# A change to a kernel

A Trainium2 kernel in raw Bass. Each change is traced through the code before it is run; then its result is given, and at the end why.

## The inputs

From the reference program:

~~~python
kernel_name = 'mk_decoder_postln_d1_seqx_r4_98a34b'
~~~

The reference program's inputs, by name, type and shape:

~~~text
x: float32 [4, 512, 256]
ctx_1024: float32 [4, 512, 256]
L0_attn_w_in: float32 [128, 256]
L0_attn_w_out: float32 [256, 128]
L0_attn_w_gate: float32 [256, 256]
L0_attn_b_gate: float32 [256]
L0_attn_log_decay: float32 [64]
L0_attn_frequency: float32 [64]
L0_attn_coupling: float32 [4, 16, 16]
L0_attn_w_mlp1: float32 [1024, 256]
L0_attn_b_mlp1: float32 [1024]
L0_attn_w_mlp2: float32 [256, 1024]
L0_attn_b_mlp2: float32 [256]
L0_attn_ln1_g: float32 [256]
L0_attn_ln1_b: float32 [256]
L0_attn_ln2_g: float32 [256]
L0_attn_ln2_b: float32 [256]
L0_xattn_wq_w: float32 [256, 256]
L0_xattn_wq_b: float32 [256]
L0_xattn_wk_w: float32 [256, 256]
L0_xattn_wk_b: float32 [256]
L0_xattn_wv_w: float32 [256, 256]
L0_xattn_wv_b: float32 [256]
L0_xattn_wo_w: float32 [256, 256]
L0_xattn_wo_b: float32 [256]
L0_ffn_Wr: float32 [48, 256]
L0_ffn_W1: float32 [48, 4, 256, 256]
L0_ffn_b1: float32 [48, 4, 256]
L0_ffn_W2: float32 [48, 4, 256, 64]
L0_ffn_b2: float32 [48, 4, 64]
~~~

## The kernel

This version passes the check below. Parts that the changes do not touch are left out, as marked.

~~~python
from contextlib import ExitStack
import numpy as np
import concourse.bass as bass
from concourse import mybir
F32 = mybir.dt.float32
BF16 = mybir.dt.bfloat16
U32 = mybir.dt.uint32
I32 = mybir.dt.int32
ALU = mybir.AluOpType
ACT = mybir.ActivationFunctionType
AX = mybir.AxisListType
P = 128
B, T, D = 4, 512, 256
# ... lines 14 to 24 left out
NPC = 3
NPR = 6
SK = NPR * HD
SX = SK + GH * NPC
# ... lines 29 to 32 left out
E, S = 48, 4
# ... lines 34 to 37 left out
RING = 6
# ... lines 39 to 83 left out
    def __init__(self, sem, per, unit=1):
# ... lines 85 to 89 left out
def build(nc, x, ctx_in, w_in, w_gate, w_out, coupling, w_mlp1, w_mlp2, w_q, w_kv, w_o, w_r,
# ... lines 91 to 93 left out
    b2_rows = nc.dram_tensor("b2_rows", (NP, NPC, 2, D), BF16, kind="Internal").ap()
    pieces = nc.dram_tensor("pieces", (2, NPC, KT, P, T), BF16, kind="Internal").ap()
    stack = ExitStack()
    with stack:
        def sb(name, shape, dt=F32):
            return stack.enter_context(nc.sbuf_tensor(name, shape, dt))
        def sem(name):
            return stack.enter_context(nc.semaphore(name))
# ... lines 102 to 104 left out
        def bank(n, k=1):
            return PS[:, n * 512:(n + k) * 512]
        X = sb("X", [P, B * TT, D])
        Y = sb("Y", [P, B * TT, D])
# ... lines 109 to 129 left out
        nst = sb("nst", [P, 2, TT, GH, NPC], BF16)
# ... lines 131 to 143 left out
        wi_s = carve(KT * P).rearrange("p (k n) -> p k n", k=KT)
        wg_s = carve(KT * D).rearrange("p (k n) -> p k n", k=KT)
        wc_s = carve(D)
        wout_s = carve(D)
        hid = carve(MT * T).rearrange("p (k n) -> p k n", k=MT)
        mlp_end = used[0]
        cb_s = carve(P)
        decay = carve(T)
        rot = carve(T)
        rot2 = carve(T)
        ysc = carve(T)
        yc = carve(T)
        ys = carve(T)
        xT1 = carve(KT * T).rearrange("p (k n) -> p k n", k=KT)
        gz = carve(TT * D).rearrange("p (t n) -> p t n", t=TT)
        hg = carve(TT * D).rearrange("p (t n) -> p t n", t=TT)
        ph_i = carve(C).bitcast(I32)
        ph = carve(C)
        mag = carve(1)
        early_sin = carve(1)
        xn1 = carve(TT * D).rearrange("p (t n) -> p t n", t=TT)
        used[0] = 0
        KTs = carve(NH * T // 2).bitcast(BF16).rearrange("p (h n) -> p h n", h=NH)
        QTs = carve(NH * T // 2).bitcast(BF16).rearrange("p (h n) -> p h n", h=NH)
        pbs = carve(2 * GH * T)
        pb = [pbs[:, n * GH * T:(n + 1) * GH * T].rearrange("p (h n) -> p h n", h=GH)
              for n in range(2)]
        oTs = carve(T)
        assert used[0] >= mlp_end
        aT = carve(KT * T).rearrange("p (k n) -> p k n", k=KT)
        Vb = carve(TT * NH * VW).rearrange("p (t h v) -> p t h v", t=TT, h=NH)
        prepared = used[0]
        kp = carve(NPC * KT * T // 2).bitcast(BF16).rearrange("p (c k n) -> p c k n", c=NPC, k=KT)
        kr = carve(KT * T).rearrange("p (k n) -> p k n", k=KT)
        cTs = [carve(KT * T).rearrange("p (k n) -> p k n", k=KT) for _ in range(2)]
        over = ring_a[:, 0, :]
        qp = over[:, 0:NPC * KT * T // 2].bitcast(BF16)\
            .rearrange("p (c k n) -> p c k n", c=NPC, k=KT)
        qr = over[:, NPC * KT * T // 2:NPC * KT * T // 2 + KT * T]\
            .rearrange("p (k n) -> p k n", k=KT)
        x2b = over[:, W1C:W1C + TT * D].rearrange("p (t n) -> p t n", t=TT)
        yr = Y[:, :, :].rearrange("p a d -> p (a d)")
        otok = yr[:, 1024:2048].rearrange("p (t n) -> p t n", t=TT)
        oT2 = yr[:, 2048:3072].rearrange("p (k n) -> p k n", k=KT)
        xs = yr[:, 3072:4096].rearrange("p (t n) -> p t n", t=TT)
        x2T = aT
        assert NPC * KT * T // 2 + KT * T <= W1C
        used[0] = 0
        slot = [ring_a[:, n, :] for n in range(3)] + [A[:, prepared:prepared + W1C + W2C]]
        slot += [carve(W1C + W2C) for _ in range(3)]
        assert used[0] <= prepared <= ARENA - W1C - W2C
        w1_of = [w[:, 0:W1C].rearrange("p (e k n) -> p e k n", e=2, k=KT) for w in slot]
        w2_of = [w[:, W1C:].rearrange("p (e s m k) -> p e s m k", e=2, s=S, m=M2 // P)
                 for w in slot]
        apart_sums = [slot[n][:, 0:B * TT * D].rearrange("p (a d) -> p a d", d=D)
                      for n in (RING - 1, 0)]
        chosen = [slot[1][:, n * B * T // 2:(n + 1) * B * T // 2].bitcast(BF16)
                  .rearrange("p (a m) -> p a m", m=P) for n in range(KEPT)]
        kept = [slot[1][:, (2 + n) * B * T // 2:(2 + n) * B * T // 2 + NPC * D // 2].bitcast(BF16)
                .rearrange("p (c d) -> p c d", c=NPC) for n in range(KEPT)]
        x_flat = X[:, :, :].rearrange("p a d -> p (a d)")
        LG2 = yr[:, 0:1024]
        top_v = yr[:, 1024:1088]
        top_i = yr[:, 1088:1152].bitcast(U32)
        top_f = yr[:, 1152:1216]
        pick = yr[:, 1216:1280]
        sel_v = yr[:, 1280:1344]
        sel_i = yr[:, 1344:1408]
        far_v = yr[:, 1408:1472]
        near_v = yr[:, 1536:1600]
        far_i = yr[:, 1472:1536]
        smx = yr[:, 1792:1800]
        wcol = yr[:, 1800:1824]
        icol = yr[:, 1824:1848].bitcast(U32)
        jcol = yr[:, 1848:1872].bitcast(U32)
        icf = yr[:, 1872:1896]
        jcf = yr[:, 1896:1920]
# ... lines 221 to 232 stand in the diff
        flat = [m[:, :, :].rearrange("p k n -> p (k n)") for m in (wkv_s, wq_s, wo_s)] + [row]
        free = [(m, a) for m in flat for a in range(0, m.shape[1], D)]
        def reuse():
            m, a = free.pop(0)
            return m[:, a:a + D]
        xg = [reuse() for _ in range(RING)]
        xgT = x_flat[:, 3584:3840].rearrange("p (k n) -> p k n", k=KT)
        ye = [reuse() for _ in range(RING)]
        small = reuse()
        sidx = [small[:, RING + n:RING + n + 1].bitcast(U32) for n in range(RING)]
        fstats = small[:, 128:128 + B * TT * 6].rearrange("p (a n) -> p a n", n=6)
        fmv = small[:, 32:32 + B * TT * 2].rearrange("p (a n) -> p a n", n=2)
        fve = small[:, 64:64 + B * TT]
        frstd = small[:, 80:80 + B * TT]
        fshift = small[:, 96:96 + B * TT]
        w_vec = sem("w_vec")
        w_in_s = sem("w_in_s")
        w_mix = sem("w_mix")
        w_gate_s = sem("w_gate_s")
        rows_in = sem("rows_in")
        w_mlp = sem("w_mlp")
        w_att = sem("w_att")
        consts = sem("consts")
        setup = sem("setup")
        trig = sem("trig")
        wc_mm = sem("wc_mm")
        x_in = signal("x_in", 1, 16)
        ln1 = signal("ln1", 2 * TT + TT)
        rs1 = signal("rs1", 2)
        xt1 = signal("xt1", 1)
        xe1 = signal("xe1", 2)
        beta = signal("beta", 2)
        rots = signal("rots", 6)
        gpre = signal("gpre", 1)
        gact = signal("gact", 1)
        yrot = signal("yrot", 4)
        hmm = signal("hmm", 1)
        hgs = signal("hgs", 1)
        res = signal("res", 3)
        ln2 = signal("ln2", 3 * TT)
        rs2 = signal("rs2", 2)
        xt2 = signal("xt2", 1)
        xe2 = signal("xe2", 2)
        m1 = signal("m1", MT)
        silu = signal("silu", MT)
        m2 = signal("m2", 1)
        ln3 = signal("ln3", 1 + 3 * TT)
        rs3 = signal("rs3", 2)
        c_in = [signal(f"c_in{n}", 1, 16) for n in range(2)]
        xs_in = signal("xs_in", 1, 16)
        xob = signal("xob", 1)
        xtp = signal("xtp", KT)
        xte = signal("xte", KT)
        kpr = signal("kpr", KT)
        qpr = signal("qpr", KT)
        ksa = signal("ksa", KT + 1)
        ksd = signal("ksd", KT + 1)
        qsa = signal("qsa", KT + 1)
        qsd = signal("qsd", KT + 1)
        k_out = signal("k_out", 1, 16)
        q_out = signal("q_out", 1, 16)
        kq_in = [signal(f"kq_in{g}", NRD, 16) for g in range(NG)]
        ones = sem("ones")
        owns = sem("owns")
        vpr = signal("vpr", 2)
        vev = signal("vev", 2)
        smm = signal("smm", NG * NSH)
        mxs = signal("mxs", NG * NSH)
        mneg = signal("mneg", NG * 4)
        ntp = signal("ntp", NG)
        nte = signal("nte", NG * 2)
        stm = signal("stm", NG * NSH)
        exq = signal("exq", NG * NSH)
        msk = signal("msk", NG * TT)
        pvs = signal("pvs", NG * TT)
        oev = signal("oev", NG)
        otp = signal("otp", NG)
        odv = signal("odv", NG * 2)
        o2t = signal("o2t", KT)
        o2e = signal("o2e", KT)
        omm = signal("omm", 2)
        ln4 = signal("ln4", 2 + 3 * TT)
        rs4 = signal("rs4", 2)
        x2t = signal("x2t", KT)
        x2e = signal("x2e", KT)
        lgm = signal("lgm", 1)
        lge = signal("lge", 1)
        x2o = signal("x2o", 2, 16)
        zsum = sem("zsum")
        b1_in = sem("b1_in")
        topk = sem("topk")
        wexp = sem("wexp")
        far_in = sem("far_in")
        icm = sem("icm")
        w1_ring = [signal(f"w1_ring{n}", 1, 16) for n in range(RING + 1)]
        w2_ring = [signal(f"w2_ring{n}", 1, 16) for n in range(RING + 1)]
        b_ring = [signal(f"b_ring{n}", 1, 16) for n in range(RING)]
        six = signal("six", 1)
        gathered = [sem(f"gathered{n}") for n in range(RING)]
        scattered = [sem(f"scattered{n}") for n in range(2)]
        apart_in = [sem(f"apart_in{n}") for n in range(B)]
        joined = sem("joined")
        places_in = sem("places_in")
        hot = sem("hot")
        xgt = signal("xgt", 1)
        xge = signal("xge", 1)
        h1m = signal("h1m", 2)
        hea = signal("hea", 1)
        hed = signal("hed", 1)
        htm = signal("htm", 2)
        hbs = signal("hbs", 2)
        gel = signal("gel", 2)
        y2m = signal("y2m", 1)
        yws = signal("yws", 2)
        ycut = sem("ycut")
        home1_in = [sem(f"home1_in{n}") for n in range(B)]
        fin_in = [sem(f"fin_in{n}") for n in range(B)]
        fsum = sem("fsum")
        three = sem("three")
        fjoin = sem("fjoin")
        flast = sem("flast")
        fnorm = sem("fnorm")
        fstat = sem("fstat")
        fvar = sem("fvar")
        froot = sem("froot")
        fout = sem("fout")
        stored = sem("stored")
        vset = sem("vset")
        pool_held = sem("pool_held")
        dve_held = sem("dve_held")
# ... lines 363 to 368 stand in the diff
        def final_sum(b, t):
            at = bank(SUMS_IN[b][t // 2])
            return at[:, (t % 2) * D:(t % 2 + 1) * D]
            return bank(b - 1, 2).rearrange("p (t d) -> p t d", d=D)
        def logit_rows(b):
            return slice(64, P) if isinstance(b, int) and b >= 2 else slice(0, 64)
        def chain(p):
            return (p % 2, p // 2) if p < APART else (0, p - APART // 2)
        x_v = x.rearrange("b (t p) d -> b p t d", p=P)
        ctx_v = ctx_in.rearrange("b (k p) t -> b p k t", p=P)
        pieces_v = [pieces[n].rearrange("c k p t -> p c k t") for n in range(2)]
        out_v = out.rearrange("b (t p) d -> p (b t) d", p=P)
        x2_v = x2_rows.rearrange("(p b t) d -> b p t d", p=P, b=B)
        sums_v = sums.rearrange("(a p b t) d -> a b p t d", p=P, b=B, a=4)
        sums_all = sums.rearrange("(a p n) d -> a p n d", p=P, a=4)
        def wide(ap, n):
            return ap.unsqueeze(1).to_broadcast([ap.shape[0], n, ap.shape[1]])
        spare_banks = [5, 7]
        score_banks, exp_banks = (0, 1, 2), (3, 4)
        def spare(k):
            return bank(spare_banks[k % 2])
        def slots(b, do, first=False, last=False):
            for g in range(NG):
                prev = (b, g - 1) if g > 0 else None if first else (b - 1, NG - 1)
                then = (b, g + 1) if g + 1 < NG else None if last else (b + 1, 0)
                for j in range(TT):
                    steps = [], [], [], []
                    for n, names in enumerate(TASKS.get((g, j), ())):
                        steps[n].extend((name, b + ahead, k) for name, k, ahead in names
                                        if not (first and ahead < 0 or last and ahead > 0
                                                or last and name == "logits"))
                    do(b, g, j, prev, then, *steps)
        early = [(name, 0, k) for name in ("query_in", "key") for k in range(KT)]
        middle = [("split_k", 0, 0), ("query", 0, 0), ("query", 0, 1), ("split_q", 0, 0)]
        late = [(name, 0, k) for *_, name, k, ahead in IN_TIME if name == "value" and ahead > 0]
        finish = [(name, B - 1, k) for *_, name, k, ahead in IN_TIME if ahead < 0]
        halves = (slice(0, NK), slice(NK, P)), (slice(NK, P), slice(0, NK))
        block = stack.enter_context(nc.Block())
        @block.sync
        def _(sp):
            sp.sem_inc(x_in.s, 16)
            sp.dma_start(X[:, 0:TT, :], x_v[0]).then_inc(x_in.s, 16)
            sp.dma_start(wi_s, w_in.rearrange("(k p) n -> p k n", p=P)).then_inc(w_in_s, 16)
            sp.dma_start(wg_s, w_gate.rearrange("(k p) n -> p k n", p=P)).then_inc(w_gate_s, 16)
            sp.wait_ge(x_in.s, x_in.now(0, 1))
            sp.dma_start(X[:, TT:2 * TT, :], x_v[1]).then_inc(x_in.s, 16)
            sp.dma_start(wm1_s, w_mlp1.rearrange("(k p) n -> p k n", p=P)).then_inc(w_mlp, 16)
            sp.dma_start(wm2_s, w_mlp2.rearrange("(k p) n -> p k n", p=P)).then_inc(w_mlp, 16)
            with sp.Fori(2, B) as b:
                sp.wait_ge(x_in.s, x_in.before(b, 1))
                sp.dma_start(X[:, bass.ts(b, TT), :], x_v[b]).then_inc(x_in.s, 16)
            sp.dma_start(row[:, R_M2:RCOLS], rows[:, R_M2:].to_broadcast([P, RCOLS - R_M2]))\
                .then_inc(rows_in, 16)
            sp.dma_start(wkv_s[:], w_kv.rearrange("(k p) n -> p k n", p=P)).then_inc(w_att, 16)
            sp.dma_start(wq_s[:], w_q.rearrange("(k p) n -> p k n", p=P)).then_inc(w_att, 16)
            sp.dma_start(wo_s[:], w_o.rearrange("(k p) n -> p k n", p=P)).then_inc(w_att, 16)
            sp.dma_start(wr_s[:], w_r.rearrange("(k p) n -> p k n", p=P)).then_inc(w_att, 16)
            sp.wait_ge(x_in.s, x_in.now(B - 1, 1))
            sp.wait_ge(rows_in, 16)
            sp.wait_ge(w_mlp, 32)
            sp.wait_ge(w_att, 64)
            def weights(u, p, first=True, second=True):
                if first:
                    sp.dma_start(slot[u][:, 0:W1C], experts[p][:, 0:W1C])\
                        .then_inc(w1_ring[u].s, 16)
                if second:
                    sp.dma_start(slot[u][:, W1C:], experts[p][:, W1C:])\
                        .then_inc(w2_ring[u].s, 16)
            sp.dma_start(b2_f, b2.rearrange("p e d -> (p e) d")).then_inc(b2_in, 16)
            for u in (1, 2):
                weights(u, u)
            sp.wait_ge(consts, CONSTS)
            for a in range(1, 4):
                sp.dma_start(sums_all[a], wide(zrow[:], B * TT)).then_inc(zsum, 16)
            for g in c_in:
                sp.sem_inc(g.s, 16)
            sp.sem_inc(xs_in.s, 16)
# ... lines 446 to 453 left out
                sp.dma_start(cTs[b % 2], ctx_v[b]).then_inc(c_in[b % 2].s, 16)
            def tokens_in(b):
                sp.wait_ge(xtp.s, xtp.before(b, KT))
                sp.dma_start(xs, X[:, bass.ts(b, TT), :]).then_inc(xs_in.s, 16)
            def key_out(b):
                sp.wait_ge(ksd.s, ksd.now(b, KT + 1))
                sp.dma_start(pieces_v[0], kp).then_inc(k_out.s, 16)
            def query_out(b):
                sp.wait_ge(qsd.s, qsd.now(b, KT + 1))
                sp.dma_start(pieces_v[1], qp).then_inc(q_out.s, 16)
            def pieces_in(b, g, n, dst, runs, landed):
                heads = slice(GH * g, GH * g + GH)
                at = GH * (g % 2)
                if g == 0:
                    sp.wait_ge(landed.s, landed.now(b, 1))
                for r, c in enumerate(runs):
                    part = pieces[n, c, g // 2].rearrange("(d h) t -> d h t", d=HD)[:, at:at + GH, :]\
                        .rearrange("d h t -> d (h t)")
                    sp.dma_start(dst[HD * r:HD * r + HD, heads, :].rearrange("p h t -> p (h t)"),
                                 part).then_inc(kq_in[g].s, 16)
            def keys_in(b, g):
                sp.wait_ge(stm.s, stm.before(b, (g + 1) * NSH))
                pieces_in(b, g, 0, KTs, K_PIECES, k_out)
            def queries_in(b, g):
                sp.wait_ge(stm.s, stm.before(b, (g + 1) * NSH))
                pieces_in(b, g, 1, QTs, Q_PIECES, q_out)
            def outputs(b):
                sp.wait_ge(ln4.s, ln4.now(b, 2 + 3 * TT))
                sp.dma_start(x2_v[b], x2b).then_inc(x2o.s, 16)
                sp.dma_start(sums_v[0, b], x2b).then_inc(x2o.s, 16)
            sp.wait_ge(ln2.s, ln2.now(B - 1, 3 * TT))
            sp.wait_ge(res.s, res.now(B - 1, 3))
            tokens_in(0)
            context_in(0)
            sp.wait_ge(b2_split, 2 * NPC - 1)
            for c in range(NPC):
                sp.dma_start(b2_rows[:, c], b2_p[:, c, :]).then_inc(b2_out, 16)
            key_out(0)
            context_in(1)
            tokens_in(1)
            sp.wait_ge(b2_out, 16 * NPC)
            sp.wait_ge(m1.s, m1.now(B - 1, MT))
            keys_in(0, 0)
            query_out(0)
            queries_in(0, 0)
            keys_in(0, 1)
            queries_in(0, 1)
            sp.wait_ge(m2.s, m2.now(B - 1, 1))
            for g in (2, 3):
                keys_in(0, g)
                queries_in(0, g)
            for b in range(B - 1):
                for g in kq_in:
                    sp.wait_ge(g.s, g.now(b, NRD))
                query_out(b + 1)
                key_out(b + 1)
                if b + 2 < B:
                    tokens_in(b + 2)
                    context_in(b + 2)
                for g in (0, 1):
                    keys_in(b + 1, g)
                    queries_in(b + 1, g)
                if b > 0:
                    outputs(b - 1)
                for g in (2, 3):
                    keys_in(b + 1, g)
                    queries_in(b + 1, g)
            weights(0, 0, second=False)
            sp.wait_ge(vpr.s, vpr.now(B - 1, 2))
            weights(3, 3)
            outputs(B - 2)
            outputs(B - 1)
            for g in w1_ring + w2_ring + b_ring:
                sp.sem_inc(g.s, 16)
            sp.wait_ge(lge.s, lge.now(B - 1, 1))
            sp.dma_start(b1_s, b1).then_inc(b1_in, 16)
            sp.wait_ge(x2o.s, x2o.now(B - 1, 2))
            sp.wait_ge(x2t.s, x2t.now(B - 1, KT))
# ... lines 532 to 537 stand in the diff
                for u in ring:
                    sp.wait_ge(h1m.s, h1m.now((r - 1) * RING + u, 2))
                    weights(u, r * RING + u, second=False)
                    sp.wait_ge(y2m.s, y2m.now((r - 1) * RING + u, 1))
                    weights(u, r * RING + u, first=False)
                    sp.dma_start(b2_s[u], b2_rows[r * RING + u].rearrange("c e d -> (c e) d")).then_inc(b_ring[u].s, 16)
            with sp.Fori(1, NP // RING - 1) as r:
                refill(r, range(RING))
            refill(NP // RING - 1, range(RING - 1))
            sp.wait_ge(y2m.s, y2m.now(NP - RING - 1, 1))
            sp.dma_start(b2_s[RING - 1],
                         b2_rows[NP - 1].rearrange("c e d -> (c e) d")).then_inc(b_ring[RING - 1].s, 16)
            sp.wait_ge(scattered[1], 16 * APART // 2)
            for b in range(B):
                tiles = slice(b * TT, (b + 1) * TT)
                sp.wait_ge(y2m.s, y2m.now(NP - RING + b, 1))
                sp.dma_start(apart_sums[0][:, tiles, :], sums_v[2, b]).then_inc(apart_in[b], 16)
                sp.wait_ge(h1m.s, h1m.now(NP - RING + b + 2, 2))
                sp.dma_start(apart_sums[1][:, tiles, :], sums_v[3, b]).then_inc(apart_in[b], 16)
            sp.wait_ge(y2m.s, y2m.now(NP - 1, 1))
            sp.wait_ge(scattered[0], 16 * (NP - KEPT - APART // 2))
            for b in range(B):
                if b == 1:
                    sp.wait_ge(yws.s, NP + 2)
                sp.dma_start(Y[:, b * TT:(b + 1) * TT, :], sums_v[1, b]).then_inc(home1_in[b], 16)
                sp.dma_start(X[:, b * TT:(b + 1) * TT, :], sums_v[0, b]).then_inc(fin_in[b], 16)
            for b in range(B - 1):
                sp.wait_ge(fout, (b + 1) * TT)
                sp.dma_start(out_v[:, b * TT:(b + 1) * TT, :], X[:, b * TT:(b + 1) * TT, :])\
                    .then_inc(stored, 16)
            sp.wait_ge(fnorm, 2)
            sp.dma_start(out_v[:, B * TT - 2:B * TT, :], X[:, B * TT - 2:B * TT, :])\
                .then_inc(stored, 16)
            sp.wait_ge(stored, 16 * (B + 1))
        @block.gpsimd
        def _(pool):
            for g in (rs1, res, rs2, rs3):
                pool.sem_inc(g.s, g.per)
            pool.sem_inc(yrot.s, yrot.per + 1)
            step = [0]
            def const(ins):
                step[0] += 1
                ins.then_inc(consts, 1)
            def settle():
                pool.wait_ge(consts, step[0])
            const(pool.memset(ident[:], 0.0))
            const(pool.memset(identb[:], 0.0))
            const(pool.memset(causal[:], 0.0))
            const(pool.memset(mhalf[:], -0.5))
            const(pool.memset(zrow[:], 0.0))
            const(pool.memset(decay, 1.0))
            const(pool.iota(ph_i, pattern=[[1, C]], base=0, channel_multiplier=0))
            settle()
            for m in (ident, identb):
                const(pool.affine_select(out=m[:], in_=m[:], compare_op=ALU.not_equal, fill=1.0,
                                         base=0, pattern=[[-1, P]], channel_multiplier=1))
            const(pool.affine_select(out=causal[:], in_=causal[:],
                                     compare_op=ALU.is_ge, fill=NEG, base=0,
                                     pattern=[[-1, P]], channel_multiplier=1))
            settle()
            const(pool.memset(decay.rearrange("p (n c) -> p n c", c=C)[:, :, C - 1:C], 0.0))
            def root(norm, rs, b, k):
                pool.wait_ge(norm.s, norm.now(b, k))
                pool.sem_inc(pool_held, 1)
                pool.tensor_scalar(ve[:], mv[:, :, 1], EPS, None, ALU.add).then_inc(rs.s, 1)
                pool.wait_ge(rs.s, rs.now(b, 1))
                pool.tensor_tensor(rstd[:], ve[:], mhalf[:], ALU.pow).then_inc(rs.s, 1)
            def rotated(b):
                pool.wait_ge(rots.s, rots.now(b, 6))
                pool.wait_ge(hmm.s, hmm.before(b, 1))
                y3 = ysc.rearrange("p (n c) -> p n c", c=C)
                pool.tensor_tensor(yc.rearrange("p (n c) -> p n c", c=C), y3,
                                   wide(cos_t[:], NCH), ALU.mult).then_inc(yrot.s, 1)
            def ahead(b):
                xb, yb = X[:, bass.ts(b, TT), :], Y[:, bass.ts(b, TT), :]
                pool.wait_ge(ln2.s, ln2.now(b, 3 * TT))
                pool.sem_inc(pool_held, 1)
                pool.tensor_tensor(xb, xb, yb, ALU.add).then_inc(res.s, 1)
                pool.wait_ge(res.s, res.now(b, 2))
                pool.wait_ge(rows_in, 16)
                pool.sem_inc(pool_held, 1)
                pool.tensor_tensor(xb, xb, wide(row[:, R_M2:R_M2 + D], TT), ALU.add)\
                    .then_inc(res.s, 1)
            def recurrence(b, then=True):
                rotated(b)
                if then:
                    root(ln1, rs1, b + 1, 2 * TT)
                root(ln2, rs2, b, 2 * TT)
                ahead(b)
            root(ln1, rs1, 0, 2 * TT)
            root(ln1, rs1, 1, 2 * TT)
            root(ln2, rs2, 0, 2 * TT)
            ahead(0)
            with pool.Fori(0, B - 2) as b:
                recurrence(b + 1)
                root(ln3, rs3, b, 1 + 2 * TT)
            recurrence(B - 1, then=False)
            root(ln3, rs3, B - 2, 1 + 2 * TT)
            pool.wait_ge(b2_in, 16)
            for c in range(NPC):
                pool.tensor_copy(b2_p[:, c, :], b2_f).then_inc(b2_split, 1)
                pool.wait_ge(b2_split, 2 * c + 1)
                if c + 1 < NPC:
                    pool.tensor_tensor(b2_f, b2_f, b2_p[:, c, :], ALU.subtract)\
                        .then_inc(b2_split, 1)
                    pool.wait_ge(b2_split, 2 * c + 2)
            pool.wait_ge(hmm.s, hmm.now(B - 1, 1))
            pool.memset(Vb, 0.0).then_inc(vset, 1)
            pool.wait_ge(vset, 1)
            pool.memset(Vb[:, :, :, HD:HD + 1], 1.0).then_inc(vset, 1)
            pool.wait_ge(vset, 2)
            pool.wait_ge(owns, 1)
            pool.wait_ge(m1.s, m1.now(B - 1, MT))
            for g in range(NG):
                if g == 2:
                    pool.wait_ge(m2.s, m2.now(B - 1, 1))
                pool.tensor_copy(KTs[SK:SX, GH * g:GH * g + GH, :],
                                 own[SK:SX, :].unsqueeze(2).to_broadcast([SX - SK, GH, T]))\
                    .then_inc(ones, 1)
            pool.wait_ge(ones, NG)
            root(ln3, rs3, B - 1, 1 + 2 * TT)
            pool.wait_ge(rs3.s, rs3.now(B - 1, 2))
            for g in (xob, msk, rs4):
                pool.sem_inc(g.s, g.per)
            def with_bias(b):
                xb = X[:, bass.ts(b, TT), :]
                pool.wait_ge(xs_in.s, xs_in.now(b, 1))
                pool.sem_inc(pool_held, 1)
                pool.tensor_tensor(xb, xb, wide(row[:, R_O:R_O + D], TT), ALU.add)\
                    .then_inc(xob.s, 1)
            def pool_slot(b, g, j, prev, then, *steps):
                pool.wait_ge(exq.s, exq.now(b, g * NSH + FIRST[j] + len(SHARED[j])))
                pool.sem_inc(pool_held, 1)
                pool.affine_select(out=pb[j % 2][:, :, 0:P], in_=pb[j % 2][:, :, 0:P],
                                   compare_op=ALU.is_ge, fill=0.0, base=0,
                                   pattern=[[0, GH], [1, P]], channel_multiplier=-1)\
                    .then_inc(msk.s, 1)
                for name, c, k in steps[0] + steps[1] + steps[2] + steps[3]:
                    if name == "bias":
                        with_bias(c)
                    elif name == "stats":
                        root(ln4, rs4, c, 2 + 2 * TT)
            slots(0, pool_slot, first=True)
            for b in range(1, B - 1):
                slots(b, pool_slot)
            slots(B - 1, pool_slot, last=True)
            root(ln4, rs4, B - 1, 2 + 2 * TT)
# ... lines 685 to 690 stand in the diff
            for c in range(NPC):
                pool.wait_ge(offs, 3 + c)
                pool.affine_select(out=pair_of, in_=pair_of, compare_op=ALU.not_equal, fill=1.0,
                                   base=-2 * c, pattern=[[-1, 2], [0, CAP]],
                                   channel_multiplier=1).then_inc(offs, 1)
            lo = slice(0, 64)
            pool.wait_ge(topk, VALUES)
            pool.tensor_copy(near_v[lo, :], top_v[64:P, ::-1]).then_inc(far_in, 1)
            pool.wait_ge(topk, ROWS)
            pool.wait_ge(zsum, 48)
            pool.wait_ge(x2o.s, x2o.now(B - 1, 2))
            def gather(p, u, again=False):
                if again:
                    pool.wait_ge(xgt.s, xgt.now(p - RING, 1))
                    pool.sem_inc(pool_held, 1)
                pool.indirect_dma_start(
                    xg[u], None, x2_rows,
                    bass.IndirectOffsetOnAxis(ap=icol[:, p:p + 1], axis=0))\
                    .then_inc(gathered[u], 16)
            def rows_of(p, u):
                pool.tensor_copy(sidx[u % RING], jcol[:, bass.ds(p, 1)]).then_inc(six.s, 1)
            def scatter(p, u):
                pool.wait_ge(six.s, six.now(p, 1))
                pool.sem_inc(pool_held, 1)
                home, ahead = chain(p)
                if ahead > 0:
                    pool.wait_ge(scattered[home], 16 * ahead)
                pool.wait_ge(yws.s, p + 3)
                pool.sem_inc(pool_held, 1)
                pool.indirect_dma_start(
                    sums, bass.IndirectOffsetOnAxis(ap=sidx[u], axis=0), ye[u], None,
                    compute_op=ALU.add).then_inc(scattered[home], 16)
            for p in range(RING):
                gather(p, p)
            pool.wait_ge(topk, TOPK)
            rows_of(0, 0)
            pool.iota(places, pattern=[[1, B * TT // 2], [B * TT, P]], base=0,
                      channel_multiplier=0).then_inc(places_in, 1)
            for n in range(2):
                pool.wait_ge(places_in, n + 1)
                pool.memset(far_off[64 * n:64 * n + 64, :], float(n * B * T + B * TT // 2))                    .then_inc(places_in, 1)
            pool.wait_ge(places_in, 3)
            for p in range(NP - KEPT):
                scatter(p, p % RING)
                if p + RING < NP:
                    gather(p + RING, p % RING, again=True)
                if p + 1 < NP - KEPT:
                    rows_of(p + 1, p + 1)
            for b in range(2):
                tiles = slice(b * TT, (b + 1) * TT)
                pool.wait_ge(joined, b + 1)
                pool.wait_ge(home1_in[b], 16)
                pool.tensor_tensor(Y[:, tiles, :], Y[:, tiles, :], apart_sums[0][:, tiles, :],
                                   ALU.add).then_inc(three, 1)
            pool.wait_ge(three, 2)
            for b in range(B - 1):
                tiles = slice(b * TT, (b + 1) * TT)
                pool.wait_ge(fvar, (b + 1) * TT)
                pool.tensor_scalar(fve[:, tiles], fmv[:, tiles, 1], EPS, None, ALU.add)\
                    .then_inc(froot, 1)
                pool.wait_ge(froot, 4 * b + 1)
                pool.tensor_tensor(frstd[:, tiles], fve[:, tiles], mhalf[:], ALU.pow)\
                    .then_inc(froot, 1)
                pool.wait_ge(froot, 4 * b + 2)
                pool.tensor_tensor(fshift[:, tiles], fmv[:, tiles, 0], frstd[:, tiles], ALU.mult)\
                    .then_inc(froot, 1)
                pool.wait_ge(froot, 4 * b + 3)
                pool.tensor_scalar(fshift[:, tiles], fshift[:, tiles], -1.0, None, ALU.mult)\
                    .then_inc(froot, 1)
            last = slice((B - 1) * TT, B * TT)
            pool.wait_ge(flast, 1)
            pool.tensor_tensor(frstd[:, last], fve[:, last], mhalf[:], ALU.pow).then_inc(froot, 1)
            pool.wait_ge(flast, 2)
            pool.wait_ge(froot, 4 * (B - 1) + 1)
            pool.tensor_tensor(fshift[:, last], fshift[:, last], frstd[:, last], ALU.mult)\
                .then_inc(froot, 1)
        @block.vector
        def _(dve):
            for g in (ln1, rots, gpre, hgs, ln2, ln3):
                dve.sem_inc(g.s, g.per)
            step = [0]
            def link(ins):
                step[0] += 1
                ins.then_inc(setup, 1)
                dve.wait_ge(setup, step[0])
# ... lines 776 to 1090 left out
            dve.wait_ge(offs, 4)
# ... lines 1092 to 1411 left out
        def _(pe):
# ... lines 1413 to 1682 left out
            read_by.update({0: None, 1: None})
            spare_banks[:] = 5, 7
            for share in SCORED:
                for banks in share:
                    scores((0, 0), banks)
            run_idle(5, 4)
            minus_max(0, 0)
            pe.wait_ge(ones, NG)
            slots(0, pe_slot, first=True)
            for b in range(1, B - 1):
                slots(b, pe_slot)
            slots(B - 1, pe_slot, last=True)
            output_half(0, (0,))
            heads_out(B - 1, NG - 1)
            output_half(0, (1,))
            pe_heads(B - 1, 1)
            run_idle(3, 2)
            output_half(1)
            pe_logits(B - 2, 0)
            run_idle(15, 2)
            o = [take(k, x2e, x2e.now(B - 1, KT)) for k in range(KT)]
            for t in range(TT):
                pe.wait_ge(ln4.s, ln4.now(B - 1, 2 + 2 * TT + t + 1))
                for k in range(KT):
                    mm = pe.transpose(o[k][:, t * P:(t + 1) * P], x2b[:, t, k * P:(k + 1) * P],
                                      ident[:])
                    if t == TT - 1:
                        mm.then_inc(x2t.s, 1)
            run_idle(3, 2)
            pe_logits(B - 1, 0)
            for g in (xgt, h1m, htm, y2m):
                pe.sem_inc(g.s, g.per)
            pe.wait_ge(topk, VALUES)
            run_idle(7, 7)
            pe.wait_ge(topk, CHOSEN)
            for a in range(2):
                half = slice(32 * a, 32 * a + 32)
                mm = pe.matmul(bank(0)[CAP * a:CAP * a + CAP, 32:64], sel_i[half, :],
                               ident[half, half], start=True, stop=True)
            mm.then_inc(icm, 1)
            run_idle(2, 7)
            pe.wait_ge(topk, WEIGHED)
            for a in range(2):
                half = slice(32 * a, 32 * a + 32)
                mm = pe.matmul(bank(0)[CAP * a:CAP * a + CAP, 0:32], sel_v[half, :],
                               ident[half, half], start=True, stop=True)
            mm.then_inc(icm, 1)
            run_idle(6, 7)
            pe.wait_ge(topk, TOPK)
            pe.wait_ge(lge.s, lge.now(B - 1, 1))
            def tokens(p, u, r):
                pe.wait_ge(gathered[u], 16 * (r + 1))
                pe.wait_ge(xge.s, xge.before(p, 1))
                for k in range(KT):
                    mm = pe.transpose(bank(0)[:, k * P:(k + 1) * P],
                                      xg[u][:, k * P:(k + 1) * P], ident[:])
                mm.then_inc(xgt.s, 1)
            def first(p, u, r):
                pe.wait_ge(xge.s, xge.now(p, 1))
                pe.wait_ge(w1_ring[u].s, w1_ring[u].now(r, 1))
                for n in range(2):
                    pe.wait_ge((hea, hed)[n].s, (hea, hed)[n].before(p, 1))
                    for k in range(KT):
                        for e in range(2):
                            mm = pe.matmul(bank(1 + n)[CAP * e:CAP * (e + 1), :],
                                           xgT[:, k, CAP * e:CAP * (e + 1)],
                                           w1_of[u][:, e, k, n * 512:(n + 1) * 512],
                                           start=(k == 0), stop=(k == KT - 1))
                    mm.then_inc(h1m.s, 1)
            def across(p):
                for a in range(2):
                    pe.wait_ge((hea, hed)[a].s, (hea, hed)[a].now(p, 1))
                    pe.wait_ge(hbs.s, hbs.before(p, a + 1))
                    for c in range(4):
                        n = 4 * a + c
                        mm = pe.transpose(bank(3 + a)[:, c * P:(c + 1) * P],
                                          HB[:, n * P:(n + 1) * P], ident[:])
                    mm.then_inc(htm.s, 1)
# ... lines 1761 to 1767 stand in the diff
                v, filling = weights or (u, r)
                pe.wait_ge(w2_ring[v].s, w2_ring[v].now(filling, 1))
                pe.wait_ge(gel.s, gel.now(p, 2))
                for sl in range(S):
                    for m in range(M2 // P):
                        c = sl * (M2 // P) + m
                        for e in range(2):
                            mm = pe.matmul(y[CAP * e:CAP * (e + 1), sl * KO:(sl + 1) * KO],
                                           hb[:, c * P + CAP * e:c * P + CAP * (e + 1)],
                                           w2_of[v][:, e, sl, m, :], start=False,
                                           stop=(m == M2 // P - 1), skip_group_check=True)
                mm.then_inc(y2m.s, 1)
            def kept_part(p, tile):
                b, t = tile // TT, tile % TT
                opens = p == NP - KEPT and t % 2 == 0
                for c in range(NPC):
                    mm = pe.matmul(final_sum(b, t), chosen[p - NP + KEPT][:, tile, :],
                                   kept[p - NP + KEPT][:, c, :], start=(opens and c == 0),
                                   stop=(tile < TT and p == NP - 1 and c == NPC - 1),
                                   skip_group_check=True)
                return mm
            def join_part(b, n, part):
                rows_of = slice(b * TT + 2 * n, b * TT + 2 * n + 2)
                return pe.matmul(bank(SUMS_IN[b][n]), ident[:],
                                 part[:, rows_of, :].rearrange("p t d -> p (t d)"),
                                 start=False, stop=(part is X), skip_group_check=True)
            pe.wait_ge(offs, 3 + NPC)
            tokens(0, 0, 0)
            first(0, 0, 0)
            tokens(1, 1, 0)
            second_bias(0, 0, 0)
            across(0)
            with pe.Fori(0, NP // RING - 1) as r:
                for u in range(RING):
                    p = r * RING + u
                    v = (u + 1) % RING
                    first(p + 1, v, r + (u + 1) // RING)
                    second(p, u, r)
                    tokens(p + 2, (u + 2) % RING, r + (u + 2) // RING)
                    second_bias(p + 1, v, r + (u + 1) // RING)
                    across(p + 1)
            r = NP // RING - 1
            for u in range(RING):
                p = NP - RING + u
                if p + 1 < NP:
                    first(p + 1, *((u + 1, r) if p + 1 < NP - 1 else (RING, 0)))
                if p == NP - 1:
                    pe.wait_ge(yws.s, NP - KEPT + 3)
                    pe.wait_ge(hot, 2)
                    for tile in range(TT):
                        kept_part(NP - KEPT, tile)
                second(p, u, r, (RING, 0) if p == NP - 1 else None)
                if p + 2 < NP:
                    tokens(p + 2, (u + 2) % RING, r + (u + 2) // RING)
                if p + 1 < NP:
                    second_bias(p + 1, u + 1, r)
                    across(p + 1)
            for tile in range(TT, B * TT):
                if tile == 3 * TT + 2:
                    pe.wait_ge(yws.s, NP + 2)
                kept_part(NP - KEPT, tile)
            pe.wait_ge(hot, 4)
            for tile in range(B * TT):
                mm = kept_part(NP - KEPT + 1, tile)
                if tile == TT - 1:
                    mm.then_inc(fjoin, 1)
            pe.wait_ge(joined, B)
            for b in range(2, B):
                for n in range(2):
                    join_part(b, n, apart_sums[0])
            for b in range(1, B):
                pe.wait_ge(fsum, b + 2)
                for n in range(2):
                    mm = join_part(b, n, X)
                mm.then_inc(fjoin, 1)
def kernel(**inputs):
    from concourse import bacc as _bacc
# ... lines 1845 to 1887 left out
~~~

## The check

Each version is built for the chip and then run in the instruction-level simulator with its race detector on. The run must end, and the outputs must be finite and agree with the reference within bounds. A version can fail by a data race, a semaphore race, a deadlock, NaN or inf, wrong values, a read of memory that it has not written, or a refusal by the build. The simulator fills memory that was never written with NaN and refuses most reads of bytes that still belong to an earlier tile.

## Change 1, to the kernel above

~~~diff
--- before.py
+++ after.py
@@ -221,12 +221,14 @@
         off = yr[:, 1920:1921]
         far_off = yr[:, 1921:1922]
         b1_s = yr[:, 2048:2432].rearrange("p (e c a) -> p e c a", e=NP, a=2)
-        pair_of = yr[0:2 * NPC, 2432:2496].bitcast(BF16)
+        pair_of = yr[:, 2432:2496].bitcast(BF16)
         places = yr[:, 2560:2560 + B * T // 2].bitcast(I32).rearrange("p (a m) -> p a m", m=P)
         HB = x_flat[:, 0:1024]
         hb = x_flat[:, 1024:2048]
         b2_s = [x_flat[0:2 * NPC, 2048 + n * D:2048 + n * D + D // 2].bitcast(BF16)
                 for n in range(RING)]
+        b2_room = x_flat[:, 2048:2048 + RING * D]
+        b2_wide = [b2_room[:, n * D:n * D + D // 2].bitcast(BF16) for n in range(RING)]
         b2_f = over[0:E, W1C:W1C + D]
         b2_p = over[0:E, W1C + D:W1C + D + NPC * D // 2].bitcast(BF16)\
             .rearrange("p (c n) -> p c n", c=NPC)
@@ -363,6 +365,7 @@
         offs = sem("offs")
         b2_in = sem("b2_in")
         b2_split = sem("b2_split")
+        b2_empty = sem("b2_empty")
         b2_out = sem("b2_out")
         VALUES, CHOSEN, SHIFTED, ROWS, WEIGHED, TOPK = 22, 31, 33, 34, 39, 40
         CONSTS, SETUP, ANGLES = 11, 10, 9
@@ -532,6 +535,7 @@
             for u in range(RING):
                 if u not in (1, 2, 3):
                     weights(u, u, first=(u > 0))
+                sp.wait_ge(b2_empty, 1)
                 sp.dma_start(b2_s[u], b2_rows[u].rearrange("c e d -> (c e) d")).then_inc(b_ring[u].s, 16)
             weights(RING, NP - 1)
             def refill(r, ring):
@@ -685,6 +689,8 @@
             pool.sem_inc(six.s, six.per * six.unit)
             pool.wait_ge(lge.s, lge.now(B - 1, 1))
             pool.wait_ge(xtp.s, xtp.now(B - 1, KT))
+            pool.memset(b2_room, 0.0).then_inc(b2_empty, 1)
+            pool.wait_ge(b2_empty, 1)
             pool.memset(off[0:64, :], 0.0).then_inc(offs, 1)
             pool.memset(off[64:P, :], float(B * T)).then_inc(offs, 1)
             pool.memset(pair_of, 0.0).then_inc(offs, 1)
@@ -1761,7 +1767,7 @@
             def second_bias(p, u, r):
                 pe.wait_ge(b_ring[u].s, b_ring[u].now(r, 1))
                 pe.wait_ge(yws.s, p + 1)
-                pe.matmul(bank(5 + u % 2)[:, 0:D], pair_of, b2_s[u], start=True, stop=False,
+                pe.matmul(bank(5 + u % 2)[:, 0:D], pair_of, b2_wide[u], start=True, stop=False,
                           skip_group_check=True)
             def second(p, u, r, weights=None):
                 y = bank(5 + u % 2)
~~~

### Trace

1. The hunks, in order.
- Hunk 1: `pair_of` widens from `yr[0:2 * NPC, 2432:2496]` to all 128 partitions, bf16 [128, 128]. `b2_room` is `x_flat[:, 2048:3584]` (RING * D = 1536 fp32). `b2_wide[n]` is the 128-partition view of the columns of `b2_s[n]`, bf16 [128, 256].
- Hunk 2: new semaphore `b2_empty`.
- Hunk 3: SP waits `b2_empty >= 1` before each first-round DMA into `b2_s[u]`.
- Hunk 4: Pool memsets `b2_room` to 0, increments `b2_empty`, and waits on it, ahead of the `off` and `pair_of` memsets.
- Hunk 5: `second_bias` contracts over 128 partitions with `b2_wide[u]`.

2. Geometry. `xgT` is `x_flat[:, 3584:3840]` and `hb` ends at 2048, so `b2_room` fits between them. With TT = 4 and D = 256, columns 2048..3072 are X tiles 8..11 (batch 2). Columns 3072..3584 are tiles 12 and 13 (batch 3). `pair_of` ends at 2496, below `places` at 2560 and above `b1_s`, which ends at 2432.

3. Values. The memset zeroes `pair_of` on all partitions. The selects with `base=-2 * c`, `pattern=[[-1, 2], [0, CAP]]` fill 1.0 where partition = 2c + e, for c = 0..2, so only rows 0..5. Rows 6..127 of both operands are zero and the product is unchanged. Refills write only rows 0..5, so the zeros last until `dma_start(X[...], sums_v[0, b])`, which follows `sp.wait_ge(y2m.s, y2m.now(NP - 1, 1))`. K = 128 with both operands bf16 in SBUF from partition 0 is a legal matmul. Pool writes only SBUF.

4. Is the memset ordered before its readers? SP's `wait_ge(b2_empty, 1)` precedes every `b2_s` DMA. PE's `second_bias` waits `b_ring[u].now(r, 1)`, which that DMA's completion raises. The chain memset, DMA, matmul holds for u = 0 and u = 5, and later rounds follow in SP order. `pair_of` is covered by `pe.wait_ge(offs, 3 + NPC)`, that is 6: three memsets plus three selects. `b2_empty` gets one increment and both waits ask for 1, so no other increment can meet them.

5. Can the new wait form a cycle? Pool reaches the memset after `root(ln4, rs4, B - 1, ...)`, `lge.now(B - 1, 1)` and `xtp.now(B - 1, KT)`. SP has itself waited on `lge.now(B - 1, 1)` earlier, so that count does not depend on anything SP issues after the new wait. `xtp` for batch 3 needs `tokens_in(3)`, issued in SP's loop long before. The wait is reachable.

6. Is the memset ordered after earlier users of X? Before the change, the first writes into these columns were SP's DMAs, guarded by `lge`, `x2o.now(B - 1, 2)` and `x2t.now(B - 1, KT)`. Pool waits only `lge` and `xtp` here, and its `x2o` wait comes later.
- The `x2o` DMAs and the `x2t` transposes read `x2b`, a view of `ring_a`, not X. Those two guards do not concern these columns.
- `tokens_in(3)` reads X tiles 12..15. `with_bias` waits `xs_in.now(b, 1)` on Pool, and the `xtp` wait also follows that DMA if the transposes wait for it.
- `with_bias(3)` writes X on Pool. Its consumer is presumably the residual add under `ln4`, in lines that are left out.

7. How far does Pool know `ln4`? `root` waits `ln4.now(3, 10)`: two adds plus eight statistics. The last four increments (11..14) are the normalising writes, which PE awaits before reading `x2b`. If they read X, the memset needs `lge` to cover them. On PE, `pe_logits(B - 2, 0)` comes first, then the transposes waiting `ln4.now(3, 11..14)`, then `pe_logits(B - 1, 0)`. `lge` has one increment per batch, so `lge.now(3, 1)` follows the batch-3 logits, provided `lge` is raised on their evacuation, in lines that are left out. That places the memset after `ln4` reaches 14 for batch 3, and batch 2 is earlier still.

8. Widened `pair_of` memset: partitions 6..127 of `yr` columns 2432..2496 lie in `oT2` (2048..3072). `oT2` feeds `output_half`, which precedes `pe_logits(B - 1, 0)` on PE. The Trainium skill, page "TensorE: Matmul & The Clock Gate", states that matmuls start and end in program order, so the `lge` wait covers those reads.

9. Pool neighbours. The memset is followed by its own wait, and the next memsets write `yr`, disjoint from X. A later start of the `b2_s` DMAs only delays weights for slots 4, 5 and 6, which are guarded by their ring semaphores.

10. Weighing. No fault follows from the printed lines. The riskiest new access is `pool.memset(b2_room, 0.0)` over X tiles 8..13 against the last batch's readers. `pool.wait_ge(lge.s, lge.now(B - 1, 1))` closes it, through PE's `ln4` waits. The residual doubt is an X reader in omitted lines. The version is expected to pass.

Verdict before the run: it passes the check (chance of passing: 85 in 100).

### Result

The version failed with a data race.

~~~text
RaceCondition: Serialization hazard (Pool instruction with Q7 core 0 writing SBUF partitions 64-79 then Pool instruction with Q7 core 4 writing SBUF partitions 64-79): the earlier instruction is Pool instruction #141 and engine Pool is only synchronized with Pool instructions through #139 when the current instruction issues; two Q7 cores both reading, or both writing, the same 16 SBUF partitions at the same time can corrupt data and hang the Pool engine (seen on trn2 hardware). Make the Pool engine wait for the earlier instruction's completion before it issues the current one.
Earlier instruction:
I-1093 :  PL Memset out=[dt.float32@Y_set+264064:[[4096, 64], [1, 1]]] mode=Const constant=1157627904  update:S[offs]++1
Current instruction:
I-1094 :  PL Memset out=[dt.bfloat16@Y_set+4864:[[8192, 128], [1, 128]]] mode=Const constant=0  update:S[offs]++1
~~~

## Trying a fix

The message says that Pool #141 writes partitions 64-79 on Q7 core 0, then the next memset writes them on core 4, while Pool knows completion only through #139. I-1093 is `pool.memset(off[64:P, :], float(B * T))`: cores count from its start partition, 64. I-1094 is `pool.memset(pair_of, 0.0)`. Widening `pair_of` from six rows to 128 set this off, and step 9 checked addresses alone. Pool must wait for both `off` increments, so `offs` at 2, before I-1094.

The same slip stands at `near_v`: the last select now reads `pair_of` 64-79 on core 4, while the copy reads `top_v[64:P, ::-1]` from core 0. `topk` can bring at most `offs` 4 through the printed DVE wait; the third select makes 6. A wait there must ask for `3 + NPC`.

~~~diff
--- before.py
+++ after.py
@@ -694,4 +694,5 @@
             pool.memset(off[0:64, :], 0.0).then_inc(offs, 1)
             pool.memset(off[64:P, :], float(B * T)).then_inc(offs, 1)
+            pool.wait_ge(offs, 2)
             pool.memset(pair_of, 0.0).then_inc(offs, 1)
             for c in range(NPC):
@@ -702,4 +703,5 @@
             lo = slice(0, 64)
             pool.wait_ge(topk, VALUES)
+            pool.wait_ge(offs, 3 + NPC)
             pool.tensor_copy(near_v[lo, :], top_v[64:P, ::-1]).then_inc(far_in, 1)
             pool.wait_ge(topk, ROWS)
~~~

The first wait counts the two `off` memsets; the second counts three memsets and three selects. Each asks only for increments that Pool issued earlier, so neither can close a cycle. The third increment follows the first wait in program order, and no printed line raises `offs` past 6, so no count is disturbed. No space changes. The remaining risk is a left-out reader or writer of the widened areas, or a Q7 pairing beyond those printed. A pass is likely. Chance of passing: 88 in 100.

The patched version passed the check.

The pass confirms the patch as a whole; no run tested either wait alone, and the patched version was not run on a chip. `pool.wait_ge(offs, 2)` cures the reported fault with a true completion order. Whether the wait for `3 + NPC` is needed rests partly on left-out DVE lines that raise `topk`. The change is kept whole; only the overlap of neighbouring Pool instructions is given up.

## Why change 1 failed

The deciding rule comes from the message: two Q7 cores must not both read, or both write, the same 16 SBUF partitions at once, whatever the columns. In the passing kernel `pair_of` covered partitions 0..5 only, so its memset and selects never reached the upper half.

The Trainium skill, page "GPSIMD Engine Reference", says consecutive Pool instructions are no barrier between cores. On trn2, such a meeting has been seen to corrupt data and hang the engine, as the message says; whether the cores meet depends on timing.

The trace in hindsight. Step 9 is true of the bytes but stopped too soon: "the next memsets write `yr`, disjoint from X." It checked the neighbours of the added `b2_room` memset only, and by bytes. Step 8 examined the widened `pair_of` memset only against earlier PE reads of `oT2`, never against the Pool instruction just before it. Step 4 counted `offs` to 6 for PE without noting that the first Pool wait, `offs >= 3`, follows all three memsets, and that no printed Pool wait on `offs` follows the third select before the `near_v` copy. The assumption was that disjoint columns make back-to-back Pool instructions safe. Step 10 was false in consequence: it found that no fault follows from the printed lines, and it named the `b2_room` memset as the riskiest access when the fault lay at the `pair_of` memset. The patched version leaves the `b2_room` memset and its waits as they were, and it passes.

To carry over. When a change widens the partition range of a Pool operand, compare it with the unwaited Pool instructions before and after it by groups of 16 partitions, not by bytes alone. Where both instructions read, or both write, a neighbour whose operand starts at a different partition, 64 against 0 here, must be known complete before the later one issues once the ranges overlap.
